# Transformer layer: latent attention, rotary cross-attention and a gated low-rank feed-forward

A Trainium2 kernel in raw Bass, and a series of changes to it. Each change is traced through the code, then its result is given.

The kernel runs one transformer layer with a hand-written instruction stream per engine, the streams ordered against each other by counting semaphores. Self-attention goes through 64 half-group jobs: the tensor engine projects queries, forms rough scores, scores and weighted values; ACT takes exponentials; DVE takes maxima and copies sums out; Pool scales weights, fills Vg and makes most of the low halves of the probabilities. Sync moves the content rows, the maxima and the head outputs by DMA, through DRAM where rows change place. A second loop over u, from FIRST to LAST - 1, interleaves cross-attention, normalisation and the feed-forward part with the last output-projection blocks, which output(v, T) sums in a PSUM bank and x1(v) adds into xs. Banks and SBUF halves are reused, so each reuse rests on a wait that counts the earlier reader.

## The inputs

The reference program's inputs, by name, type and shape:

~~~text
x: float32 [8, 128, 512]
ctx_4096: float32 [8, 128, 512]
itok_BxS2_0_2047: int32 [8, 128]
L0_attn_Wq_down: float32 [512, 64]
L0_attn_Wq_up: float32 [64, 512]
L0_attn_Wq_rope: float32 [512, 8192]
L0_attn_Wkv_down: float32 [512, 64]
L0_attn_Wk_up: float32 [64, 512]
L0_attn_Wv_up: float32 [64, 512]
L0_attn_Wk_rope: float32 [512, 64]
L0_attn_Wo: float32 [512, 512]
L0_xattn_Wq: float32 [512, 512]
L0_xattn_Wk: float32 [512, 128]
L0_xattn_Wv: float32 [512, 128]
L0_xattn_Wo: float32 [512, 512]
L0_ffn_gate_w: float32 [8, 512]
L0_ffn_base_w: float32 [512, 512]
L0_ffn_base_b: float32 [512]
L0_ffn_lora_A: float32 [8, 16, 512]
L0_ffn_lora_B: float32 [8, 512, 16]
~~~

## The kernel

This version passes the check below. Parts that the changes do not touch are left out, as marked.

~~~python
import math
from collections import namedtuple
from contextlib import ExitStack
import concourse.bass as bass
from concourse import mybir
F32 = mybir.dt.float32
F16 = mybir.dt.float16
I32 = mybir.dt.int32
ALU = mybir.AluOpType
ACT = mybir.ActivationFunctionType
AX = mybir.AxisListType
P = 128
B, S, DM = 8, 128, 512
TOK = B * S
KT = DM // P
HALF = TOK // 2
EPS = 1e-5
WS = 256.0
H, HD, RD, LAT = 128, 4, 64, 64
GH = 4
NG = H // GH
HT = H // KT
GW = GH * RD
CR = 3 * HD
CROW = RD
MROW = RD + GH * CR
MS = 16.0
PSC = 64.0
ATT_SCALE = float(HD + RD) ** -0.5
VC = HD + 1
XH, NKV, XD_, THETA = 32, 8, 16, 10000.0
REP = XH // NKV
HF = XD_ // 2
XT_H = P // XD_
XS = float(XD_) ** -0.5
XVC = XD_ + 1
KW = NKV * XD_
XROW = P // 2
X3 = 3 * XD_
UQ, UC = XT_H // 2, XT_H // 2 + XT_H // REP
NU = B * KT
TWO_PI = (6.28125, 0.0019340515136718750, 1.2556659146e-06)
MAGIC = 1.5 * 2 ** 23
E, R, SCALING = 8, 16, 2.0
AG = E * R + E
NH = 2 * NG
QG = NG // KT
LG = 3
G0 = NG - LG
LATE = NH - 2 * LG
TURN = LATE + LG
Job = namedtuple("Job", "g t n r p s k w")
def job(h):
    if h < LATE:
        g, t, k = h // 2, h % 2, h // 2 % 2
    else:
        g = G0 + h - LATE if h < TURN else NG - 1 - (h - TURN)
        t, k = h // TURN, (0, 2, 1, 3)[h % 4]
    return Job(g, t, h, h // 2, h // 2 % 2, h % 2, k, g % 2)
def ago(g, par, t, d):
    if isinstance(g, int):
        return job(2 * g + t - d) if 0 <= 2 * g + t - d < NH else None
    back = (d - t + 1) // 2
    r, p, t = (g - back if back else g), (par + back) % 2, (t - d) % 2
    return Job(r, t, 2 * r + t, r, p, t, p, p)
def later(n, first):
    return not isinstance(n, int) or n >= first
BY_DVE = range(LATE - 3, TURN - 4)
def pool_lows(n, b):
    return 4 * n + b + 1 - (sum((m, 3) <= (n, b) for m in BY_DVE) if isinstance(n, int) else 0)
def dve_lows(n):
    return sum(m <= n for m in BY_DVE)
def shares(h):
    return [(T, h - (16 * T + 26)) for T in range(KT - 1) if 0 <= h - (16 * T + 26) < B]
def build(nc, x, ctxT, pos, wdkr, wup, wqr, wo, xwq, xwkv, xwo, bw, ag, lb, bb, out):
    es = ExitStack()
    with es:
        def sem(name):
            return es.enter_context(nc.semaphore(name))
# ... lines 80 to 135 left out
        QC = sb("QC", [P, 2, 2, GH, HALF], F16)
        qs_at = top[0]
        QS = sb("QS", [P, 2, 2, GH, HALF], F16)
        kc_at = top[0]
        KC = sb("KC", [P, 2, TOK], F16)
        KS = sb("KS", [P, TOK], F16)
        pr_at = top[0]
        PR = sb("PR", [P, B // 2, GH * S])
        Ph = sb("Ph", [P, B, GH * S], F16)
        v_at = top[0]
        V = sb("V", [P, 2, B, H, VC], F16)
        Vg = sb("Vg", [P, 2, 2, B, 32], F16)
        os_at = top[0]
        OS = sb("OS", [P, 2, GH * S])
# ... lines 150 to 157 left out
        CS = sb("CS", [P, 2, TOK], F16)
# ... lines 159 to 161 left out
        U = sb("U", [P, KT, TOK])
        SU = sb("SU", [P, TOK])
# ... lines 164 to 193 left out
        KQ = sb("KQ", [P, 4, UC, S], F16)
# ... lines 195 to 213 left out
        XPT = sb("XPT", [P, 2, 2, REP * S])
        OW = sb("OW", [P, 2 * S])
# ... lines 216 to 229 left out
        PS = es.enter_context(nc.psum_tensor("PS", [P, 8, 512], F32))
        PT16 = PS[:, 0, :].bitcast(F16)
        YD = nc.dram_tensor("q_content_parts", [H, CR, TOK], F16, kind="Internal").ap()
        XD = nc.dram_tensor("k_content_parts", [H, CR, TOK], F16, kind="Internal").ap()
        OD = nc.dram_tensor("head_outputs", [NG, GH * VC, GH, B, S], F32, kind="Internal").ap()
        WD = nc.dram_tensor("wqr_parts", [LG, P, 2, KT, GW], F16, kind="Internal").ap()
# ... lines 236 to 240 left out
        s_wdh, s_wds = sem("wd_high"), sem("wd_split")
        s_c, s_ce, s_cl, s_kc = sem("c_ready"), sem("c_high"), sem("c_low"), sem("k_copied")
        s_u, s_uh, s_ul, s_uv = sem("up_ready"), sem("up_high"), sem("up_low"), sem("v_high")
        s_vu, s_vl = sem("v_ready"), sem("v_low")
# ... lines 245 to 252 left out
        s_qd = [sem("qs_in0"), sem("qs_in1")]
        s_b, s_e, s_pv, s_oe = sem("b_ready"), sem("exp_ready"), sem("pv_ready"), sem("o_out")
        s_ph, s_pl, s_dl = sem("p_high"), sem("p_low"), sem("p_low_by_dve")
        s_od = [sem("o_stored0"), sem("o_stored1")]
        s_ud = [sem(f"u_in{T}") for T in range(KT)]
        s_ue = sem("u_in_last_half")
        s_yl = [sem(f"y_in_late{k}") for k in range(4)]
        s_wa, s_wp = sem("w_high_by_act"), sem("w_low_half")
        s_wd2 = sem("w_scaled_half")
        s_wst, s_wr = sem("w_stored"), sem("w_back")
        s_un, s_o1, s_x1 = sem("u_norm"), sem("o1_ready"), sem("x1_ready")
        s_out = sem("stored")
        s_wx, s_ctx, s_pos, s_ffn = sem("xw_in"), [sem(f"ctx_in{k}") for k in range(KT)], sem("pos_in"), sem("ffn_in")
        s_red, s_sc = sem("angles_ready"), sem("sincos_ready")
        s_kw, s_kvh, s_kvl = sem("kvw_in"), sem("ctx_high"), sem("kvw_low")
        s_ctl = sem("ctx_low")
        s_kv, s_kvo, s_kvr, s_kx = sem("kv_ready"), sem("kv_out"), sem("k_roped"), sem("k_spread")
        s_xh, s_xl = sem("weights_high"), sem("weights_low")
        n_var = [sem(f"var_ready{n}") for n in range(3)]
        n_sd = [sem(f"rstd_ready{n}") for n in range(3)]
        n_xn = [sem(f"normed{n}") for n in range(3)]
        n_tp = [sem(f"normed_turned{n}") for n in range(3)]
        n_th = [sem(f"normed_high{n}") for n in range(3)]
        n_tl = [sem(f"normed_low{n}") for n in range(3)]
        s_xq, s_xqp, s_xqr = sem("xq_ready"), sem("xq_read"), sem("xq_roped")
        s_xvz, s_ow, s_bk = sem("xv_zeros"), sem("xo_copied"), sem("xo_turned")
        s_xqa, s_qst, s_kst = sem("xq_added"), sem("xq_high"), sem("xk_parts")
        s_xt, s_kq = sem("kq_turned"), sem("kq_out")
        s_s, s_xm, s_ex = sem("xs_ready"), sem("xmax_ready"), sem("xexp_ready")
        s_xmt, s_xme, s_xmd = sem("xmax_turned"), sem("xmax_out"), [sem("xmax_in0"), sem("xmax_in1")]
        s_st = sem("scores_by_key_ready")
        s_xo, s_xon = sem("xo_ready"), sem("xo_out")
        s_ot, s_oT, s_oTl, s_o2, s_x2 = sem("oT_ready"), sem("oT_high"), sem("oT_low"), sem("o2_ready"), sem("x2_ready")
        s_xb, s_lg, s_ge = sem("bias_added"), sem("low_ready"), sem("low_out")
        s_gx, s_gy = sem("gate_ready"), sem("gate_exp")
        s_lw, s_lt, s_lT, s_f, s_x3 = sem("low_weighted"), sem("lowT_ready"), sem("lowT_out"), sem("ffn_ready"), sem("x3_ready")
        bF = (6, 7)
        EARLY = 6
        O1_AT = {2: 6, 4: 7}
        FIRST, LAST = -2 * KT, (B + 3) * KT - 3
        bQ, bA, bB, bM, bO = (0, 1), (2, 3), (4, 5), 6, 7
        def o1_bank(v):
            return v if v < EARLY else bF[1]
        def kc(k):
            return KC[:, k] if k < 2 else KC2[:, k - 2]
        def base_bank(v):
            return bF[1] if v < B - 2 else 2 + v % 2
        bT = (0, 1, 6, 7)
        block = es.enter_context(nc.Block())
        def latents(CS, KS):
            return [(CS[:, w], 2 + t, RD * w, t) for t in range(2) for w in range(2)] + \
                [(KS, 2 + t, RD * t, t) for t in range(2)]
        def up_item(i):
            u = (0, 2, 1, 3)[i] if i < 4 else i
            return u // 4, u // 2 % 2, u % 2, seat("u", i)
        filled = [("u", i) for i in range(12)]
        for n in range(B):
            filled += [("kv", n), ("v", n)]
            if n >= 4:
                filled += [("u", 8 + n)]
        def seat(kind, n):
            return 4 + filled.index((kind, n)) % 4
        def seated(kind, n):
            return filled[max(filled.index((kind, n)) - 4, 0)]
        def looped(eng, half, first, last):
            with eng.Fori(0, (last - first + 1) // 2) as i:
                for g, par in ((2 * i + first, 1), (2 * i + first + 1, 0)):
                    for t in range(2):
                        half(g, par, t)
        def spelled(half, first, last):
            for g in range(first, last + 1):
                for t in range(2):
                    half(g, g % 2, t)
        def reached(g, first, behind=0):
            return not isinstance(g, int) or first <= g < NG + behind
        @block.sync
        def _(sp):
            for b in range(B):
                sp.dma_start(xs[:, b, :], x[b]).then_inc(s_x[b], 16)
            sp.dma_start(wd_raw[:], wdkr).then_inc(s_wd, 16)
            sp.dma_start(up[:], wup).then_inc(s_up, 16)
# ... lines 334 to 347 left out
            def contents(g, par):
                if not isinstance(g, int) or g >= 2:
                    sp.wait_ge(s_b, 8 * (g - 1))
                for j in range(GH):
# ... lines 352 to 356 left out
            def late_contents(j):
# ... lines 358 to 362 left out
                if j.k >= 2:
                    sp.wait_ge(s_kc, 4)
                sp.dma_start(kc(j.k)[CROW:MROW, sl], XD[j.g * GH:(j.g + 1) * GH, :, sl].rearrange("h r k -> (h r) k")
                             ).then_inc(s_yl[j.n % 4], 16)
            def q_again(j):
                sp.wait_ge(s_qh, 4 * j.n + 4)
                sp.dma_start(QS[RD:P, j.p, j.s], QC[0:RD, j.p, j.s]).then_inc(s_qd[j.s], 16)
            def maxima(j):
                sp.wait_ge(s_me, j.n + 1)
                sp.dma_start(QC[MROW:MROW + 1, j.p, j.s], mT[:, j.s, :]).then_inc(s_md[j.s], 16)
            def outputs(j):
                sp.wait_ge(s_oe, j.n + 1)
                for b in range(4):
                    sp.dma_start(OD[bass.ds(j.g, 1), :, :, 4 * j.t + b, :].rearrange("a r j q -> (a r) j q"),
                                 OS[32 * b:32 * b + GH * VC, j.s, :]).then_inc(s_od[j.s], 16)
            def w_in(g, par):
                sp.dma_start(Wraw[:, par], wqr[bass.ds(g, 1)].rearrange("a p k n -> (a p) k n")).then_inc(s_w[par], 16)
            def half(g, par, t):
                J = lambda d: ago(g, par, t, d)
                if J(2):
                    maxima(J(2))
                if t == 0 and reached(g, 2):
                    contents(g, par)
                if t == 1:
                    sp.wait_ge(s_ws, g + 1)
                    w_in(g + 2, par)
                q_again(J(1))
                if J(4):
                    outputs(J(4))
            def late_half(h):
                maxima(job(h - 2))
                if h == NH - 2:
                    sp.wait_ge(s_q, 2 * h)
                    sp.wait_ge(s_wst, 16)
                    sp.dma_start(W16[:, G0 % 2], WD[0]).then_inc(s_wr, 16)
                q_again(job(h - 1))
                if h + 1 < NH:
                    late_contents(job(h + 1))
                outputs(job(h - 4))
                if h == LATE:
                    sp.wait_ge(s_ws, G0 + 1)
                    w_in(NG - 1, G0 % 2)
                    sp.dma_start(WD[0], W16[:, G0 % 2]).then_inc(s_wst, 16)
            def gather(T, j, x0, x1, done):
                src = OD[T * QG:(T + 1) * QG].rearrange("g r j b q -> g r j (b q)")
                rows = slice(j * P // GH, (j + 1) * P // GH)
                sl = slice(x0 * S, x1 * S)
                sums = src[:, VC * j + HD:VC * (j + 1), j, sl].to_broadcast([QG, HD, (x1 - x0) * S])
                sp.dma_start(U[rows, T, sl], src[:, VC * j:VC * j + HD, j, sl]).then_inc(done, 16)
                sp.dma_start(SU[rows, sl], sums).then_inc(done, 16)
# ... lines 413 to 418 left out
            def half_quarter(t, j):
                for s in range(2):
                    sp.wait_ge(s_od[s], 64 * (NG if t else (TURN + 1 - s) // 2))
                sp.wait_ge(s_un, B * (KT - 2) + B // 2 * (t + 1))
                gather(KT - 1, j, t * B // 2, (t + 1) * B // 2, s_ue if t else s_ud[KT - 1])
# ... lines 424 to 443 left out
            for T in range(KT - 1):
                looped(sp, half, 8 * T + (5 if T else 7), 8 * T + 8)
                for j in range(GH):
                    spelled(half, 8 * T + 9 + j, 8 * T + 9 + j)
                    quarter(T, j)
            late_contents(job(LATE))
            for h in range(LATE, NH):
                late_half(h)
            maxima(job(NH - 2))
# ... lines 453 to 465 left out
            def x_maxima(u):
                sp.wait_ge(s_xme, u + 1)
                for h in range(2):
                    row = XROW * h + X3
                    sp.dma_start(KQ[row:row + 1, u % 4, 0:UQ, :], xmT[REP * h:REP * (h + 1), u % 2, :]).then_inc(s_xmd[u % 2], 16)
            def result(b):
                sp.wait_ge(s_x3, b + 1)
                sp.dma_start(out[b], xs[:, b, :]).then_inc(s_out, 16)
# ... lines 474 to 481 left out
        def _(pool):
# ... lines 483 to 506 left out
            def high(g, par):
                if not isinstance(g, int) or g >= 2:
                    pool.wait_ge(s_q, 4 * (g - 1))
                pool.wait_ge(s_w[par], 8 * (g - par) + 16)
                nc.gpsimd.tensor_tensor(Wh[:, par], Wraw[:, par], wscale[:].to_broadcast([P, KT, GW]), ALU.mult).then_inc(s_pch, 1)
            def rest(g, par):
                pool.wait_ge(s_pch, 2 * g + 2)
                nc.gpsimd.tensor_tensor(Wraw[:, par], Wraw[:, par], wscale[:].to_broadcast([P, KT, GW]), ALU.mult).then_inc(s_pch, 1)
                pool.wait_ge(s_pch, 2 * g + 3)
                nc.gpsimd.tensor_tensor(Wl[:, par], Wraw[:, par], Wh[:, par], ALU.subtract).then_inc(s_ws, 1)
            def values(g, par):
                if not isinstance(g, int) or g >= 2:
                    pool.wait_ge(s_pv, 2 * (g - 1))
                nc.gpsimd.tensor_copy(
                    Vg[:, par].rearrange("p a b c -> p (a b) c")[:, :, 0:GH * VC],
                    V[:].rearrange("p a b h c -> p (a b) (h c)")[:, :, bass.ds(g * (GH * VC), GH * VC)]).then_inc(s_vg, 1)
            def late_values(j):
                pool.wait_ge(s_pv, j.n - 3)
                nc.gpsimd.tensor_copy(
                    Vg[:, j.p, :, 4 * j.s:4 * j.s + 4, 0:GH * VC],
                    V[:, :, 4 * j.t:4 * j.t + 4, j.g * GH:(j.g + 1) * GH, :].rearrange("p a b h c -> p a b (h c)")
                ).then_inc(s_vg, 1)
            def p_low(j):
                for b in range(3 if isinstance(j.n, int) and j.n in BY_DVE else 4):
                    pool.wait_ge(s_ph, 4 * j.n + b + 1)
                    nc.gpsimd.tensor_tensor(Pl[:, 4 * j.s + b], PR[:, b], Ph[:, 4 * j.s + b], ALU.subtract).then_inc(s_pl, 1)
            def late_rest(g):
                par, n = g % 2, g - G0
                pool.wait_ge(s_wa, n)
                for p in range(2):
                    w = Wraw[:, par, :, p * P:(p + 1) * P]
                    nc.gpsimd.tensor_tensor(w, w, wscale[:].to_broadcast([P, KT, P]), ALU.mult).then_inc(s_wd2, 1)
                    pool.wait_ge(s_wd2, 2 * n - 1 + p)
                    nc.gpsimd.tensor_tensor(Wl[:, par, :, p * P:(p + 1) * P], w, Wh[:, par, :, p * P:(p + 1) * P], ALU.subtract
                                            ).then_inc(s_wp, 1)
            pool.wait_ge(n_xn[0], B)
            pool.wait_ge(s_wds, 1)
            high(0, 0)
            rest(0, 0)
            for k in range(KT):
                pool.wait_ge(s_kvh, k + 2)
                nc.gpsimd.tensor_tensor(CTl[:, k], ctx_raw[:, k], CTh[:, k], ALU.subtract).then_inc(s_ctl, 1)
            pool.wait_ge(s_ce, 6)
            for i in range(2):
                nc.gpsimd.tensor_copy(KC[0:RD, i, :], KS[0:RD, :]).then_inc(s_kc, 1)
            high(1, 1)
            rest(1, 1)
            pool.wait_ge(s_kvl, 1)
            nc.gpsimd.memset(V[:, 0, :, :, HD], 1.0)
            nc.gpsimd.memset(V[:, 1, :, :, HD], 0.0).then_inc(s_zero, 1)
            pool.wait_ge(s_vl, B)
            pool.wait_ge(s_zero, 4)
            values(0, 0)
            pool.wait_ge(s_vg, 1)
            nc.gpsimd.memset(KC2[96:P], MS).then_inc(s_zero, 1)
            pool.wait_ge(s_zero, 5)
            for i in range(2):
                nc.gpsimd.tensor_copy(KC2[0:RD, i, :], KS[0:RD, :]).then_inc(s_kc, 1)
            pool.wait_ge(s_kc, 4)
            def half(g, par, t):
                J = lambda d: ago(g, par, t, d)
                if t == 0:
                    high(g + 1, 1 - par)
                if J(3):
                    if t == 0:
                        p_low(J(3))
                if t == 0:
                    rest(g + 1, 1 - par)
                    if reached(g, 2):
                        values(g - 1, 1 - par)
                if t == 1:
                    p_low(J(3))
            spelled(half, 1, 2)
            looped(pool, half, 3, G0 - 1)
            for h in range(LATE, NH):
                p_low(job(h - 3))
                if h < TURN - 1:
                    late_rest(job(h).g + 1)
                if h == LATE:
                    values(G0 - 1, (G0 - 1) % 2)
                else:
                    late_values(job(h - 1))
                if h == TURN:
                    nc.gpsimd.memset(xvz[:], 0.0).then_inc(s_xvz, 1)
                if h == TURN + 1:
                    pool.wait_ge(s_kvo, B)
                    pool.wait_ge(s_xvz, 1)
                    nc.gpsimd.tensor_copy(xvz[:, :, :, 0:XVC], xv[:]).then_inc(s_xvz, 1)
                if h == TURN + 2:
                    pool.wait_ge(s_red, 1)
                    nc.gpsimd.tensor_copy(id16, ident[:]).then_inc(s_kx, 1)
            late_values(job(NH - 1))
            pool.wait_ge(s_q, 2 * NH)
            nc.gpsimd.memset(kst[:, :, :, :, X3], MS).then_inc(s_kx, 1)
            for n in range(NH - 3, NH):
                p_low(job(n))
            pool.wait_ge(s_kx, 2)
            def inverse(n, b):
                if 0 <= b < B:
                    pool.wait_ge(n_var[n], b + 1)
                    nc.gpsimd.tensor_tensor(rstd[:, n, b:b + 1], rstd[:, n, b:b + 1], power[:], ALU.pow).then_inc(n_sd[n], 1)
            for u in range(FIRST, LAST):
                b, r = (u + 1) // KT, (u + 1) % KT
                if r == 0 and 0 <= b - 2 < B:
                    v = b - 2
                    if v == 0:
                        pool.wait_ge(s_ffn, 80)
                    pool.wait_ge(n_xn[2], v + 1)
                    nc.gpsimd.tensor_tensor(xs[:, v, :], xs[:, v, :], bias[:], ALU.add).then_inc(s_xb, 1)
                if r == 1 and 0 <= b + 1 < B:
                    v = b + 1
                    pool.wait_ge(s_xqp, v + 1)
                    if v == 0:
                        pool.wait_ge(s_b, 4 * NH)
                    if v >= 2:
                        pool.wait_ge(s_xt, KT * (v - 1))
                    q, t = (w.rearrange("p (h d) -> p h d", d=XD_) for w in (qr[:], rt[:, 0]))
# ... lines 624 to 646 left out
        def _(act):
# ... lines 648 to 656 left out
            def x_high(b):
                act.wait_ge(n_tp[0], b + 1)
                nc.scalar.activation(XTh[:, :, b * S:(b + 1) * S],
                                     PS[:, bT[b % 4], :].rearrange("p (k s) -> p k s", k=KT), ACT.Copy).then_inc(n_th[0], 1)
            def ctx_high(k):
                act.wait_ge(s_ctx[k], 16)
                nc.scalar.activation(CTh[:, k], ctx_raw[:, k], ACT.Copy).then_inc(s_kvh, 1)
            def latent_high(n):
                to, bank, r, t = latents(CS, KS)[n]
                act.wait_ge(s_c, (1, 1, 2, 2, 3, 4)[n])
                nc.scalar.activation(to[0:RD, t * HALF:(t + 1) * HALF], PS[r:r + RD, bank, :], ACT.Copy,
                                     scale=1 / WS).then_inc(s_ce, 1)
# ... lines 669 to 725 left out
            def late_high(g):
                par = g % 2
                act.wait_ge(s_w[par], 16 * (g // 2 + 1))
                act.wait_ge(s_q, 2 * (LATE + g - 1 - G0))
                if g == NG - 1:
                    act.wait_ge(s_wst, 16)
                nc.scalar.activation(Wh[:, par], Wraw[:, par], ACT.Copy, scale=WS).then_inc(s_wa, 1)
            def half(g, par, t):
                J = lambda d: ago(g, par, t, d)
                if J(1) and later(J(1).n, 2):
                    q_high(J(1), 1)
                if isinstance(g, int) and LATE <= 2 * g + t < TURN - 1:
                    late_high(J(0).g + 1)
                if J(3):
                    p_high(J(3))
                for b in range(4):
                    if J(2):
                        exps(J(2), b)
                    if b == 0:
                        q_high(J(0), 0)
            spelled(half, 1, 2)
            looped(act, half, 3, G0 - 1)
            spelled(half, G0, NG - 1)
            def split_high(n):
                h, w = ((Wxh, wx_raw), (woh, xwo_sb), (bwh, bw_raw), (agh, ag_raw))[n]
                nc.scalar.activation(h[:], w[:], ACT.Copy, scale=WS).then_inc(s_xh, 1)
# ... lines 752 to 782 left out
            def turned_out(u):
                if 0 <= u + 2 < NU:
# ... lines 785 to 788 left out
                    nc.scalar.activation(KQ[:, v % 4].rearrange("p c s -> p (c s)"), PT16[:, 0:UC * S], ACT.Copy).then_inc(s_kq, 1)
            for u in range(FIRST, LAST):
                b, r = (u + 1) // KT, (u + 1) % KT
                turned_out(u)
# ... lines 793 to 832 left out
        def _(dve):
            chain = [0]
            def link(ins):
                chain[0] += 1
                ins.then_inc(s_dch, 1)
                dve.wait_ge(s_dch, chain[0])
# ... lines 839 to 878 left out
            def v_low(b):
                dve.wait_ge(s_uv, b + 1)
                nc.vector.scalar_tensor_tensor(V[:, 1, b, :, 0:HD], PS[:, seat("v", b), :].rearrange("p (h d) -> p h d", d=HD),
                                               1 / WS, V[:, 0, b, :, 0:HD], ALU.mult, ALU.subtract).then_inc(s_vl, 1)
# ... lines 883 to 943 left out
            def o_out(j):
                dve.wait_ge(s_pv, j.n + 1)
                if later(j.r, 1):
                    dve.wait_ge(s_od[j.s], 64 * j.r)
                nc.vector.tensor_copy(OS[:, j.s, :], PS[:, bO, :]).then_inc(s_oe, 1)
            def p_low(j):
                dve.wait_ge(s_ph, 4 * j.n + 4)
                nc.vector.tensor_tensor(Pl[:, 4 * j.s + 3], PR[:, 3], Ph[:, 4 * j.s + 3], ALU.subtract).then_inc(s_dl, 1)
            def half(g, par, t):
                J = lambda d: ago(g, par, t, d)
                h = 2 * g + t if isinstance(g, int) else None
                if J(1) and later(J(1).n, 2):
                    q_low(J(1), 1)
                if J(4):
                    o_out(J(4))
                if h == 2:
                    max_out(job(0))
                if h is not None and 22 <= h < 26:
                    angles(h - 22)
                for b in range(4):
                    row_max(J(1), b)
                    if b == 1 and h is not None:
                        for piece in shares(h):
                            inverse_sums(*piece)
                    if b == 2 and h is not None and h - 3 in BY_DVE:
                        p_low(J(3))
                q_low(J(0), 0)
                if h is not None:
                    for piece in shares(h):
                        apply_sums(*piece)
                max_out(J(1))
# ... lines 975 to 979 left out
            def apply_sums(T, b):
                sl = slice(b * S, (b + 1) * S)
                dve.wait_ge(s_dch, chain[0])
                nc.vector.tensor_tensor(U[:, T, sl], U[:, T, sl], SU[:, sl], ALU.mult).then_inc(s_un, 1)
            def normalise(T, b):
                sl = slice(b * S, (b + 1) * S)
                dve.wait_ge(*((s_ud[T], 32 * GH) if T < KT - 1 or b < B // 2 else (s_ue, 32 * GH)))
                link(nc.vector.reciprocal(SU[:, sl], SU[:, sl]))
                nc.vector.tensor_tensor(U[:, T, sl], U[:, T, sl], SU[:, sl], ALU.mult).then_inc(s_un, 1)
# ... lines 989 to 992 left out
            spelled(half, 21, 24)
            looped(dve, half, 25, G0 - 1)
            spelled(half, G0, NG - 1)
            def k_rope(half):
                b0 = half * B // 2
# ... lines 998 to 1013 left out
            def split_low(n):
                l, w, h = ((Wxl, wx_raw, Wxh), (wol, xwo_sb, woh), (bwl, bw_raw, bwh), (agl, ag_raw, agh))[n]
                dve.wait_ge(s_xh, n + 1)
                nc.vector.scalar_tensor_tensor(l[:], w[:], WS, h[:], ALU.mult, ALU.subtract).then_inc(s_xl, 1)
# ... lines 1018 to 1075 left out
            def gate_last(b):
# ... lines 1077 to 1083 left out
                dve.wait_ge(s_lw, b + 1)
            def x1(v):
                dve.wait_ge(s_o1, v + 1)
                nc.vector.tensor_tensor(xs[:, v, :], xs[:, v, :], PS[:, o1_bank(v), :], ALU.add).then_inc(s_x1, 1)
            o_out(job(NH - 4))
            q_low(job(NH - 1), 1)
            for b in range(4):
                row_max(job(NH - 1), b)
            normalise(KT - 2, 6)
            max_out(job(NH - 1))
            normalise(KT - 2, 7)
            split_low(0)
            o_out(job(NH - 3))
            o_out(job(NH - 2))
            normalise(KT - 1, 0)
            normalise(KT - 1, 1)
            x1(0)
            for u in range(FIRST, LAST):
                b, r = (u + 1) // KT, (u + 1) % KT
# ... lines 1103 to 1130 left out
                    norm_rows(2, b - 2)
                    if 0 <= b + 1 < B:
                        v = b + 1
                        dve.wait_ge(s_xq, v + 1)
                        if v >= 1:
                            dve.wait_ge(s_xqr, v)
                        rope(PS[:, bF[0], :], rt, XH, v, cosq, sinq).then_inc(s_xqp, 1)
                        dve.wait_ge(s_xqp, v + 1)
                        if v == 0:
                            dve.wait_ge(s_b, 4 * NH)
                        nc.vector.tensor_tensor(qr[:], rt[:, 0], rt[:, 1], ALU.add).then_inc(s_xqa, 1)
                if r == 1:
                    norm_stats(1, b + 2)
                if r == 2:
                    norm_rows(1, b + 2)
                    if 0 <= b - 2 < B:
                        gate_first(b - 2)
                if r == 3:
                    if b - 1 == B - 1:
                        norm_stats(2, b - 1)
                    if 0 <= b - 2 < B:
                        gate_last(b - 2)
                    if b - 1 < B - 1:
                        norm_stats(2, b - 1)
                if u == FIRST:
                    rope_factors()
                if u == FIRST + 1:
                    x1(1)
                    k_rope(0)
                if u == FIRST + 2:
                    normalise(KT - 1, 2)
                    o_out(job(NH - 1))
                if u == FIRST + 3:
                    normalise(KT - 1, 3)
                    x1(2)
                if u == FIRST + 4:
                    x1(3)
                if u == -1:
                    for v in range(B // 2, EARLY):
                        normalise(KT - 1, v)
                    for v in range(B // 2, EARLY):
                        x1(v)
                if u in (1, 2, 3):
                    split_low(u)
                if u in (1, 3):
                    normalise(KT - 1, 6 + u // 2)
                if u == 2:
                    k_rope(1)
                if u in O1_AT:
                    x1(O1_AT[u])
        @block.tensor
        def _(pe):
            mm = nc.tensor.matmul
            def parts(bank, xh, xl, wh, wl, c0, c1, start=True, stop=True):
                for k in range(KT):
                    for n, (xt, wt) in enumerate([(xh, wh), (xh, wl), (xl, wh)]):
                        last = mm(PS[:, bank, 0:c1 - c0], xt[:, k], wt[:, k, c0:c1],
                                  start=(start and k == 0 and n == 0), stop=(stop and k == KT - 1 and n == 2))
                return last
            pe.wait_ge(s_id, 1)
            for b in range(B):
                pe.wait_ge(n_xn[0], b + 1)
                if b >= 4:
                    pe.wait_ge(n_tl[0], b - 3)
                for k in range(KT):
                    last = nc.tensor.transpose(PS[:, bT[b % 4], k * S:(k + 1) * S], xn[:, b, k * P:(k + 1) * P], ident[:])
                last.then_inc(n_tp[0], 1)
            pe.wait_ge(s_wds, 1)
            down = [(wd_h, XTh), (wd_h, XTl), (wd_l, XTh)]
            for t in range(2):
                pe.wait_ge(n_tl[0], 4 * (t + 1))
                for k in range(KT):
                    for n, (wt, xt) in enumerate(down):
                        last = mm(PS[:, 2 + t, :], wt[:, k, 0:2 * LAT], xt[:, k, t * HALF:(t + 1) * HALF],
                                  start=(k == 0 and n == 0), stop=(k == KT - 1 and n == 2))
                last.then_inc(s_c, 1)
            def bank_read(kind, n):
                last, i = seated(kind, n)
                pe.wait_ge({"u": s_ul, "kv": s_kvo, "v": s_vl}[last], i + 1)
# ... lines 1210 to 1220 left out
            def project(j, c, q):
                sl = slice(j.t * HALF, (j.t + 1) * HALF)
                split = isinstance(j.n, int) and LATE < j.n < TURN
                if q == 0:
                    if c == 0 and split:
                        pe.wait_ge(s_wa, j.g - G0)
                    elif c == 0 and isinstance(j.n, int) and j.n == NH - 1:
                        pe.wait_ge(s_wr, 16)
# ... lines 1229 to 1232 left out
                for i in range(3 * q, 3 * q + 3):
                    k, n = products[i]
                    if split and i == 2 * KT:
                        pe.wait_ge(s_wp, 2 * (j.g - G0) - 1 + c)
                    wt, xt = ((Wh, XTh), (Wh, XTl), (Wl, XTh))[n]
                    last = mm(PS[:, bQ[c], :], wt[:, j.w, k, c * P:(c + 1) * P], xt[:, k, sl],
# ... lines 1239 to 1258 left out
            def rough_scores(j, i):
                b = 4 * j.t + i
                if i == 0:
                    if not later(j.n, 1):
                        pe.wait_ge(s_kc, 2)
                        pe.wait_ge(s_cl, 6)
                    if isinstance(j.n, int) and j.n >= LATE:
                        pe.wait_ge(s_yl[j.n % 4], 80 * ((j.n - LATE) // 4 + 1))
                    elif j.t == 0:
                        pe.wait_ge(s_y[j.p], (j.g - j.p) * 40 + 80)
                    pe.wait_ge(s_qh, 4 * j.n + 4)
                if later(j.n, 1) or i >= 2:
                    pe.wait_ge(s_m, 4 * j.n + i - 1)
                for h in range(GH):
# ... lines 1273 to 1291 left out
            def scores(j, i):
                b = 4 * j.t + i
                if i == 0:
                    pe.wait_ge(s_md[j.s], 16 * (j.r + 1))
                    pe.wait_ge(s_qd[j.s], 16 * (j.r + 1))
                    pe.wait_ge(s_ql, 4 * j.n + 4)
                if later(j.n, 1) or i >= 2:
                    pe.wait_ge(s_e, 4 * j.n + i - 1)
                to = PS[:, bB[i % 2], :].rearrange("p (j q) -> p j q", j=GH)
                mm(to, kc(j.k)[0:MROW + 1, b * S:(b + 1) * S], QC[0:MROW + 1, j.p, j.s, :, i * S:(i + 1) * S], start=True, stop=False)
                mm(to, KS[:, b * S:(b + 1) * S], QS[:, j.p, j.s, :, i * S:(i + 1) * S], start=False, stop=True).then_inc(s_b, 1)
            def weigh(j):
                if isinstance(j.n, int) and j.n in BY_DVE:
                    pe.wait_ge(s_dl, dve_lows(j.n))
                pe.wait_ge(s_pl, pool_lows(j.n, 3))
                if isinstance(j.n, int) and j.n >= LATE:
                    pe.wait_ge(s_vg, LATE // 2 + j.n - LATE + 1)
                elif j.t == 0:
                    pe.wait_ge(s_vg, j.g + 1)
                if later(j.n, 1):
                    pe.wait_ge(s_oe, j.n)
                for n, (probs, part) in enumerate(((Ph, 0), (Ph, 1), (Pl, 0))):
                    for b in range(4):
# ... lines 1315 to 1317 left out
            def half(g, par, t):
                J = lambda d: ago(g, par, t, d)
                for n in range(8):
                    project(J(0), n // KT, n % KT)
                    if n == 0 and isinstance(g, int) and 2 * g + t == 2:
                        pe.wait_ge(s_ul, 16)
                        pe.wait_ge(s_vl, B)
                        max_turn(job(0))
                    if 1 <= n <= 4:
                        rough_scores(J(1), n - 1)
                    if 3 <= n <= 6:
                        scores(J(2), n - 3)
                    if n == 7:
                        max_turn(J(1))
                        if J(3):
                            weigh(J(3))
            def output(v, T):
                pe.wait_ge(s_un, B * T + v + 1)
                last = mm(PS[:, o1_bank(v), :], U[:, T, v * S:(v + 1) * S], wo_sb[:, T, :], start=(T == 0), stop=(T == KT - 1))
                if T == KT - 1:
                    last.then_inc(s_o1, 1)
            spelled(half, 1, 2)
            looped(pe, half, 3, G0 - 1)
            spelled(half, G0, NG - 1)
            pe.wait_ge(s_wo, 16)
            for i in range(4):
# ... lines 1344 to 1346 left out
                if i < KT - 1:
                    output(0, i)
            pe.wait_ge(s_ql, 4 * NH)
            for i in range(4):
                scores(job(NH - 2), i)
                if i < KT - 1:
                    output(1, i)
                if i == 0:
                    max_turn(job(NH - 1))
            weigh(job(NH - 3))
            pe.wait_ge(s_m, 4 * NH)
            for T in range(KT - 1):
                output(2, T)
            for i in range(4):
                scores(job(NH - 1), i)
                if i < KT - 1:
                    output(3, i)
            weigh(job(NH - 2))
            output(0, KT - 1)
            pe.wait_ge(s_e, 4 * NH)
            for T in range(KT - 1):
                output(4, T)
            weigh(job(NH - 1))
            output(1, KT - 1)
            def base(v):
                parts(base_bank(v), Ah2[:, v % 2], Al2[:, v % 2], bwh, bwl, 0, DM, stop=False)
            last_read = {}
            def take(bank, sem, value):
                if bank in last_read:
                    pe.wait_ge(*last_read[bank])
                last_read[bank] = (sem, value)
# ... lines 1378 to 1392 left out
            def x_rough(u):
                pe.wait_ge(s_kq, u + 1)
                if u >= 1:
                    pe.wait_ge(s_xm, 2 * u)
                for j in range(REP):
                    for h in range(2):
                        r = XROW * h
                        last = mm(PS[:, 2 + h, j * S:(j + 1) * S], KQ[r:r + X3, u % 4, j], KQ[r:r + X3, u % 4, UQ + 2 * j // REP],
                                  start=True, stop=True)
                        if j == REP - 1:
                            last.then_inc(s_s, 1)
            def x_max_turn(u):
                pe.wait_ge(s_xm, 2 * u + 2)
                pe.wait_ge(s_kq, min(u + 2, NU))
                nc.tensor.transpose(PS[0:2 * REP, 0, 3 * S:], xm[:, u % 2], ident[:]).then_inc(s_xmt, 1)
# ... lines 1408 to 1446 left out
            for u in range(FIRST, LAST):
# ... lines 1448 to 1473 left out
                            base(v)
                        pe.wait_ge(s_lT, v + 1)
                        pe.wait_ge(s_ffn, 80)
                        mm(PS[:, base_bank(v), :], lowT[:, v % 2], lb_sb[:], start=False, stop=True).then_inc(s_f, 1)
                    norm_turn(2, b - 2, bF[0])
                if r == 2:
                    if 0 <= b - 2 < B:
                        v = b - 2
                        pe.wait_ge(n_tl[2], v + 1)
                        take(bF[1], s_ge, v + 1)
                        pe.wait_ge(s_xl, 4)
                        parts(bF[1], Ah2[:, v % 2], Al2[:, v % 2], agh, agl, 0, AG).then_inc(s_lg, 1)
                        if v == B - 1:
                            base(v)
                    if 0 <= b - 1 < B:
                        v = b - 1
                        pe.wait_ge(s_xon, KT * (v + 1))
                        take(bF[0], s_oTl, v + 1)
                        for k in range(KT):
                            last = nc.tensor.transpose(PS[:, bF[0], k * S:(k + 1) * S], O2[:, v % 2, k * P:(k + 1) * P], ident[:])
                        last.then_inc(s_ot, 1)
                if r == 3:
                    if 0 <= b - 1 < B:
                        v = b - 1
                        pe.wait_ge(s_oTl, v + 1)
                        take(bF[1], s_x2, v + 1)
                        pe.wait_ge(s_xl, 2)
                        parts(bF[1], O2h[:, v % 2], O2l[:, v % 2], woh, wol, 0, DM).then_inc(s_o2, 1)
                    if b - 2 == B - 2:
                        base(B - 2)
                    norm_turn(1, b + 2, bF[0])
                if u == FIRST + 2:
                    for T in range(KT - 1):
                        output(5, T)
                if u == FIRST + 3:
                    output(2, KT - 1)
                    output(3, KT - 1)
                if u == FIRST + 4:
                    pe.wait_ge(s_oe, NH)
                    for T in range(KT - 1):
                        output(EARLY, T)
                if u in O1_AT:
                    v = O1_AT[u]
                    take(bF[1], s_x1, v + 1)
                    for T in range(KT):
                        if v > EARLY or T == KT - 1:
                            output(v, T)
                if 0 <= u + 2 < NU:
                    x_rough(u + 2)
                if 0 <= u + 1 < NU:
                    x_max_turn(u + 1)
                if u == -1:
                    output(4, KT - 1)
                    output(5, KT - 1)
                if u == 0:
                    pe.wait_ge(s_x1, EARLY)
                if 0 <= u < NU:
                    x_scores(u)
                if 0 <= u - 1 < NU:
                    x_weigh(u - 1)
def kernel(**inputs):
    import numpy as np
    import concourse.bacc as bacc
    from concourse.bass_utils import run_bass_kernel_spmd
    a = {k: np.asarray(v) for k, v in inputs.items()}
    rows = lambda w: np.ascontiguousarray(w.reshape(KT, P, -1).transpose(1, 0, 2))
    arrays = {
        "x": a["x"],
        "ctxT": rows(a["ctx_4096"].reshape(TOK, DM).T),
        "pos": np.ascontiguousarray(a["itok_BxS2_0_2047"].T),
        "wdkr": rows(np.concatenate([a["L0_attn_Wq_down"], a["L0_attn_Wkv_down"], a["L0_attn_Wk_rope"]], 1)),
        "wup": np.ascontiguousarray(np.stack([np.concatenate([a[f"L0_attn_W{w}_up"]] * 2, 0) for w in "qkv"], 1)),
        "wqr": np.ascontiguousarray(a["L0_attn_Wq_rope"].reshape(KT, P, NG, GW).transpose(2, 1, 0, 3)),
        "wo": rows(a["L0_attn_Wo"].reshape(KT, NG // KT, GH, HD, DM).transpose(0, 2, 1, 3, 4).reshape(DM, DM)),
        "xwq": rows(a["L0_xattn_Wq"]),
        "xwkv": rows(np.concatenate([a["L0_xattn_Wk"], a["L0_xattn_Wv"]], 1)),
        "xwo": rows(a["L0_xattn_Wo"]),
        "bw": rows(a["L0_ffn_base_w"].T),
        "ag": rows(np.concatenate([a["L0_ffn_lora_A"].reshape(P, DM).T, a["L0_ffn_gate_w"].T], 1)),
        "lb": np.ascontiguousarray(a["L0_ffn_lora_B"].transpose(0, 2, 1).reshape(P, DM)),
        "bb": a["L0_ffn_base_b"].reshape(1, DM),
    }
    nc = bacc.Bacc("TRN2", target_bir_lowering=False, num_devices=1)
    args = [nc.dram_tensor("in_" + k, v.shape, mybir.dt.from_np(v.dtype), kind="ExternalInput").ap() for k, v in arrays.items()]
    out = nc.dram_tensor("y", (B, S, DM), F32, kind="ExternalOutput").ap()
# ... lines 1559 to 1562 left out
~~~

## The check

Each version is built for the chip and then run in the instruction-level simulator with its race detector on. The run must end, and the outputs must be finite and agree with the reference within bounds. A version can fail by a data race (a PSUM bank conflict among them), a semaphore race, a deadlock, NaN or inf, wrong values, a read of memory that it has not written, or a refusal by the build. The simulator fills memory that was never written with NaN and refuses most reads of bytes that still belong to an earlier tile.

## Change 1, to the kernel above

~~~diff
--- before.py
+++ after.py
@@ -1508,16 +1508,12 @@
                 if u == FIRST + 3:
                     output(2, KT - 1)
                     output(3, KT - 1)
-                if u == FIRST + 4:
-                    pe.wait_ge(s_oe, NH)
-                    for T in range(KT - 1):
-                        output(EARLY, T)
                 if u in O1_AT:
                     v = O1_AT[u]
+                    pe.wait_ge(s_oe, NH)
                     take(bF[1], s_x1, v + 1)
                     for T in range(KT):
-                        if v > EARLY or T == KT - 1:
-                            output(v, T)
+                        output(v, T)
                 if 0 <= u + 2 < NU:
                     x_rough(u + 2)
                 if 0 <= u + 1 < NU:
~~~

On the tensor engine the early partial products of output(EARLY, T) and their s_oe wait move from u == FIRST + 4 into the O1_AT branch, which now issues every T of a block together. Two things are to be checked: whether bank bF[1] is free from the first product until x1 has read it, and whether every s_un count awaited there is reached without DVE first needing later tensor work.

`bF[1]` is bank 7, which is also `bO`. DVE's last head-output copy out of it, `o_out(job(NH - 1))`, is the 64th increment of `s_oe`, and `pe.wait_ge(s_oe, NH)` now stands ahead of the first product at u == 2. There b is 0 and r is 3, so the `parts` into `bF[1]` under `0 <= b - 1 < B` is skipped. `take` records (s_x1, 7); x1(6) is DVE's seventh increment, and the `take` at u == 4 waits for it. The sum occupies the bank for a shorter stretch, inside the one it had from FIRST + 4 on, and `start=(T == 0)` opens it.

output(6, T) waits for `s_un` at 7, 15, 23 and 31. DVE has 24 after `normalise(KT - 2, 7)`, before its loop; 31 comes from `normalise(KT - 1, 6)` at u == 1, one step before x1(6) asks for `s_o1` at 7. The wait for 31 already stood in this branch at u == 2, and the three moved counts are lower. `o_out(job(NH - 1))` also precedes that normalise on DVE, so no wait gains a later supplier.

Verdict: it passes the check.

Result: the version passed the check.

## Change 2, on top of change 1

~~~diff
--- before.py
+++ after.py
@@ -562,7 +562,6 @@
             pool.wait_ge(s_zero, 5)
             for i in range(2):
                 nc.gpsimd.tensor_copy(KC2[0:RD, i, :], KS[0:RD, :]).then_inc(s_kc, 1)
-            pool.wait_ge(s_kc, 4)
             def half(g, par, t):
                 J = lambda d: ago(g, par, t, d)
                 if t == 0:
~~~

The change removes the Pool engine's wait for s_kc to reach 4, which stood between the two copies of KS into KC2 and the main loop. Two things are to be checked: whether every tensor read of KC2 rows 0:RD is ordered after those copies through late_contents and s_yl, and whether every later write to bytes of KS or KC2 is ordered after the copies have finished.

`s_kc` has four increments, two from the copies into KC and two from those into KC2. `kc(k)` returns KC2 for k of 2 or 3, which `job` yields only at h of 59, 61 and 63. For these, late_contents runs `sp.wait_ge(s_kc, 4)` before the DMA that raises `s_yl[j.n % 4]`, and rough_scores waits for 80, 80 and 160 there. scores of the same job follows, behind `s_md`. The tensor reads therefore follow both copies without Pool's own wait.

The printed later write to KC2 is that DMA: rows CROW to MROW, 64 to 111, apart from rows 0 to 63 and behind the same count of 4. KS is read until scores(job(63)), behind job 63's `s_yl`; a write ordered after that read is ordered after the copies. Pool's next instruction, in high(2, 0), reads Wraw and writes Wh. The Trainium skill (GPSIMD Engine Reference) gives each core its own 16 partitions in every instruction, taken in turn, and the copies and this instruction all start at partition 0, so here no core meets another core's bytes.

Verdict: it passes the check.

Result: the version passed the check.

## Change 3, on top of change 1

~~~diff
--- before.py
+++ after.py
@@ -293,6 +293,7 @@
         bQ, bA, bB, bM, bO = (0, 1), (2, 3), (4, 5), 6, 7
         def o1_bank(v):
             return v if v < EARLY else bF[1]
+        O1_AT = {5: 4, 7: 5, 8: 6, 11: 7}
         def kc(k):
             return KC[:, k] if k < 2 else KC2[:, k - 2]
         def base_bank(v):
@@ -583,7 +584,7 @@
                 if h < TURN - 1:
                     late_rest(job(h).g + 1)
                 if h == LATE:
-                    values(G0 - 1, (G0 - 1) % 2)
+                    values(LATE // 2 - 1, 1)
                 else:
                     late_values(job(h - 1))
                 if h == TURN:
@@ -1165,11 +1166,9 @@
                     x1(2)
                 if u == FIRST + 4:
                     x1(3)
-                if u == -1:
-                    for v in range(B // 2, EARLY):
-                        normalise(KT - 1, v)
-                    for v in range(B // 2, EARLY):
-                        x1(v)
+                if u in (-1, 0):
+                    normalise(KT - 1, u + 5)
+                    x1(u + 5)
                 if u in (1, 2, 3):
                     split_low(u)
                 if u in (1, 3):
~~~

The change rebinds O1_AT to list blocks 4 to 7, rewrites the arguments of values at h == LATE, and spreads DVE's handling of blocks 4 and 5 over u == -1 and u == 0. Two things are to be checked: whether values fills the half of Vg that weigh reads for group G0 - 1, and whether each block is added by x1 exactly once, after its own output.

`LATE // 2 - 1` is 28, the same group as G0 - 1, but the second argument turns from 0 to 1, so at h == 58 Pool writes all of Vg[:, 1]. Inside values the wait is `s_pv` at 2 * (28 - 1) = 54, which covers jobs 0 to 53, groups up to 26. Vg[:, 1] holds group 27, put there by `values(g - 1, 1 - par)` at g of 28, for jobs 54 and 55. weigh(job(54)) brings `s_pv` to 55, the count late_values(job(58)) awaits before replacing batches 0 to 3 of that half. At 54, Pool may overwrite Vg[:, 1] while the matmuls of weigh(job(54)) still read it: a race. Jobs 56 and 57, with p of 0, would find group 26 in Vg[:, 0].

At the second place, x1(4) runs at u == -1 and x1(5) at u == 0, and `x1(O1_AT[u])` runs them again at 5 and 7, so x1 runs twice for both blocks. Those steps need output products issued after weigh(job(56)), which waits for that write in `s_vg`, so the write to Vg is met first.

Verdict: it fails with a data race.

Result: the version failed with a data race.

~~~text
RaceCondition: Single-core race (core 0)
WRITE(Vg_93) without proper synchronization with prior op READ(Vg_93) which is PE instruction #3690, but this WRITE is only synchronized with PE instructions through #3680.
Prior Instruction I-6923 :  PE Matmult out=[dt.float32@PS_set+3584:[[4096, 32], [1, 512]]] in=[dt.float16@Pl_100_set:[[4096, 128], [1, 512]], dt.float16@Vg_93_set+512:[[1024, 128], [1, 32]]] start_tensor_calc=False stop_tensor_calc=True tile_size=(128, 32) tile_position=(0, 0) 
Current Instruction I-1813 :  PL TensorCopy wait:S[pv_ready]>=54 out=[dt.float16@Vg_93_set+512:[[1024, 128], [32, 16], [1, 20]]] in=[dt.float16@V_92_set+560:[[10240, 128], [640, 16], [1, 20]]]  update:S[vg_ready]++1
~~~

## Change 4, to the kernel above

~~~diff
--- before.py
+++ after.py
@@ -562,7 +562,6 @@
             pool.wait_ge(s_zero, 5)
             for i in range(2):
                 nc.gpsimd.tensor_copy(KC2[0:RD, i, :], KS[0:RD, :]).then_inc(s_kc, 1)
-            pool.wait_ge(s_kc, 4)
             def half(g, par, t):
                 J = lambda d: ago(g, par, t, d)
                 if t == 0:
~~~

The change lets the Pool engine enter its main loop without first waiting for s_kc to count both copies of KS into KC2. Two things are to be checked: whether any later write over the bytes of KS or KC2 is ordered after those copies, and whether the s_kc wait in late_contents, followed by s_yl, orders the copies before rough_scores and scores read KC2.

After the two copies Pool enters half(1, 1, 0), whose first instruction, in high(2, 0), reads Wraw and writes Wh[:, 0]. The copies start at partition 0, as does this one, and the Trainium skill (GPSIMD Engine Reference) states that core k serves partitions 16k to 16k+15 and starts the next instruction after its share of the last. Neither bytes nor cores cross. Sync's later DMA into `kc(j.k)[CROW:MROW, sl]` fills rows 64 to 111, while the copies fill 0 to 63, and for KC2 it stands behind `sp.wait_ge(s_kc, 4)`. That DMA's own overlap with the memset of rows 96 and up is covered too, since the copies are issued after `pool.wait_ge(s_zero, 5)`.

Four copies raise `s_kc` once each, so 4 means both KC2 copies are complete. Jobs below 58 have k of 0 or 1; KC2 serves jobs 59, 61 and 63. Their rough_scores waits for `s_yl` at 80, 80 and 160, counts that include the DMA behind that `s_kc` wait, and scores of a job comes after its rough_scores. scores(job(63)) also reads KS, so a write that waits for that read comes after the copies.

Verdict: it passes the check.

Result: the version passed the check.
